# A change to a kernel

A Trainium2 kernel in raw Bass. Each change is traced through the code before it is run; then its result is given, and at the end why.

## The inputs

From the reference program:

~~~python
kernel_name = 'mk_vit_tower_cls_d2_tok_img1024_r4_f848ba'
~~~

The reference program's inputs, by name, type and shape:

~~~text
x: float32 [16, 3, 96, 96]
cls_tok: float32 [1, 1, 256]
L0_tok_W: float32 [256, 768]
L0_tok_b: float32 [256]
L0_tok_cls_token: float32 [1, 1, 256]
L0_tok_pos_embed: float32 [1, 37, 256]
L0_attn_Wq: float32 [256, 256]
L0_attn_Wk: float32 [256, 256]
L0_attn_Wv: float32 [256, 256]
L0_attn_Wo: float32 [256, 256]
L0_attn_lambda_q1: float32 [16]
L0_attn_lambda_k1: float32 [16]
L0_attn_lambda_q2: float32 [16]
L0_attn_lambda_k2: float32 [16]
L0_attn_ln_w: float32 [32]
L0_attn_ln_b: float32 [32]
L0_ffn_weight: float32 [256, 256]
L0_ffn_disha: float32 [64, 256]
L1_attn_q_proj: float32 [256, 256]
L1_attn_k_proj: float32 [256, 256]
L1_attn_v_proj: float32 [256, 256]
L1_attn_o_proj: float32 [256, 256]
L1_ffn_W_router: float32 [256, 4]
L1_ffn_W1: float32 [4, 256, 1024]
L1_ffn_b1: float32 [4, 1024]
L1_ffn_Wo: float32 [1024, 256]
L1_ffn_bo: float32 [256]
L1_ffn_ln_gamma: float32 [256]
L1_ffn_ln_beta: float32 [256]
~~~

## The kernel

This version passes the check below. Parts that the changes do not touch are left out, as marked.

~~~python
from contextlib import ExitStack
import math
import numpy as np
import concourse.bass as bass
from concourse import mybir
F32 = mybir.dt.float32
F32R = mybir.dt.float32r
BF16 = mybir.dt.bfloat16
ALU = mybir.AluOpType
ACT = mybir.ActivationFunctionType
AX = mybir.AxisListType.X
P = 128
B, CIN, IMG, PATCH = 16, 3, 96, 16
NP = IMG // PATCH
PD = CIN * PATCH * PATCH
S = NP * NP + 2
E = 256
EC = E // P
PC = PD // P
G = 2
GB = B // G
TT = 102
GT = 3
GN = GT * TT
NT = G * GT
N = G * GN
H0, D0 = 8, 16
H1, D1 = 16, 16
HC = H1 // EC
KT = 3
KC = -(-H1 // KT)
KR = KT * S
VW = D1 + 1
NX = 4
FF = 1024
FC = FF // P
PAIRS = B // 2
HALF = 64
LAMBDA_INIT = 0.8 - 0.6 * math.exp(-0.3 * 12)
RMS_EPS, LN_EPS, LN_EPS_OUT = 1e-8, 1e-5, 1e-12
SCALE0 = 1.0 / D0 ** 0.25
SCALE1 = 1.0 / D1 ** 0.5
MASKED = -1e30
NORMS = 5
NV = 4
ROWS = 3 + NP * NP + 1
PAIR_EARLY = {NT: 0, NT + 1: 1}
KEYS_EARLY = {(NT - 1, 0): (0, (0, 1, 2)), (NT - 1, 1): (0, (3, 4, 5)), (NT - 1, 2): (0, (6, 7)),
              (NT - 1, 3): (1, (0, 1, 2)), (NT - 1, 4): (1, (3, 4, 5, 6, 7))}
QK_LATE = {0: (0, 1), 1: (2, 3)}
KEYS_LATE = {1: 0, 2: 1}
def route_steps(slot):
    return [(i, slot - 2 * i) for i in reversed(range(GT)) if 0 <= slot - 2 * i < 4]
def pair_routes(p, half):
    return route_steps(2 * (p - PAIRS // G) + half) if p >= PAIRS // G else []
def tower_kernel(nc, patches, tok_w, rows, sel, wqkv, rope, lam, lnwb, wo0, wf, disha, wq1, wk1, wv1,
                 wo1, hmask, vmask, vones, causal, rowsel, ident_in, wr, w1, b1, low, wo2, tail, out):
    with ExitStack() as ctx:
        def sb(name, shape, dt=F32):
            return ctx.enter_context(nc.sbuf_tensor(name, shape, dt))
        def sem(name):
            return ctx.enter_context(nc.semaphore(name))
        bank = [ctx.enter_context(nc.psum_tensor(f"bank{i}", [P, 512], F32)) for i in range(8)]
# ... lines 64 to 81 left out
        low_sb = sb("low_sb", [2 * NX, 2])
        wo2_sb = sb("wo2_sb", [P, FC, E])
        tail_sb = sb("tail_sb", [P, 3 * E + NX])
        bo_sb = tail_sb[:, 0:E]
# ... lines 86 to 102 left out
        lnwb_s = sb("lnwb_s", [P, 2])
        pool_b = sb("pool_b", [P, FC * N])
        hT = pool_b[:, :].rearrange("p (c n) -> p c n", c=FC)
        patches_sb = pool_b[:, 0:PC * N].rearrange("p (t c n) -> p t c n", t=NT, c=PC)
        ms = sb("ms", [P, 2, 2, H0])
# ... lines 108 to 120 left out
        def sb_early(name, shape, dt=F32):
            return early.enter_context(nc.sbuf_tensor(name, shape, dt))
# ... lines 123 to 194 left out
        ot_done, ot_copied = sem("ot_done"), sem("ot_copied")
        logit_done, oh_ready, ohb_done = sem("logit_done"), sem("oh_ready"), sem("ohb_done")
        xm_ready, ohT_copied = sem("xm_ready"), sem("ohT_copied")
        w_hi_ready, w_lo_ready, b1_ready = sem("w_hi_ready"), sem("w_lo_ready"), sem("b1_ready")
        x3_split = sem("x3_split")
        ff_done, ff_ready, y_done = sem("ff_done"), sem("ff_ready"), sem("y_done")
        xbo_ready, hb_ready, yo_ready, y_taken = sem("xbo_ready"), sem("hb_ready"), sem("yo_ready"), sem("y_taken")
        def tile_cols(t):
            return slice(t * TT, (t + 1) * TT)
        def pair_cols(p, i):
            b = 2 * p + i
            at = (b // GB) * GN + (b % GB) * S
            return slice(at, at + S)
# ... lines 208 to 236 left out
        def _(pe):
            mm = nc.tensor.matmul
            def turn(k, t, src, psum, rows_=TT):
                for c in range(EC):
                    last = nc.tensor.transpose(psum[:, c * P:c * P + rows_], src[0:rows_, c * P:(c + 1) * P],
                                               ident[0:rows_, 0:rows_])
                last.then_inc(turned[k], 1)
            def project(t):
                pe.wait_ge(d_patch[t], 16)
                if t:
                    pe.wait_ge(h_ready, t)
                for c in range(PC):
                    mm(bank[2][0:TT, 0:E], patches_sb[:, t, c, :], tok_w_sb[:, c, :],
                       start=(c == 0), stop=False)
                mm(bank[2][0:TT, 0:E], sel_sb[:, tile_cols(t)], rows_sb[:, :],
                   start=False, stop=True).then_inc(proj_done, 1)
# ... lines 253 to 280 left out
            def to_ffn(t):
                pe.wait_ge(xn_ready[1], t + 1)
                turn(2, t, xn[:, t, :], bank[5])
                pe.wait_ge(copied[2], t + 1)
                pe.wait_ge(wo_added, t + 1)
                for c in range(EC):
                    last = mm(bank[3][0:TT, 0:E], xTf[:, c, :], wf_sb[:, c, :], start=(c == 0), stop=(c == EC - 1))
                last.then_inc(ffn_done, 1)
            def to_second(t):
                pe.wait_ge(xn_ready[2], t + 1)
                if t:
                    pe.wait_ge(copied[3], t)
                turn(3, t, xn[:, t, :], bank[6])
            def qk_unit(g, i, o):
                w, c_out = (wq1_sb, i) if i < EC else (wk1_sb, i - EC)
                if g and i == 0:
                    pe.wait_ge(copied[3], NT)
                if g and i >= EC:
                    pe.wait_ge(qk1_copied, EC + i + 1)
                for c in range(EC):
                    last = mm(o[:, 0:GN], w[:, c, c_out * P:(c_out + 1) * P],
                              x1T[:, c, g * GN:(g + 1) * GN], start=(c == 0), stop=(c == EC - 1))
                last.then_inc(qk1_done, 1)
            def values(p):
                pe.wait_ge(x3_ready, p + 1)
                if p:
                    pe.wait_ge(v1_copied, p)
                for i in range(2):
                    for c in range(EC):
                        last = mm(bank[7][0:KR, i * E:(i + 1) * E],
                                  x3[:, p % 2, i, c, :, :].rearrange("p j k -> p (j k)"), wv1_sb[:, c, :],
                                  start=(c == 0), stop=(c == EC - 1))
                last.then_inc(v1_done, 1)
            def scores(p):
                g = 2 * p // GB
                pe.wait_ge(qk1_copied, 2 * EC * (g + 1))
                if p:
                    pe.wait_ge(s1_sub, p)
                for c in range(EC):
                    o = bank[c][:, 0:HC * S]
                    mm(o, rowsel_sb[:, :], causal_sb[:, :].unsqueeze(1).to_broadcast([S, HC, S]),
                       start=True, stop=False, skip_group_check=True)
                    for i in range(2):
                        b = (2 * p + i) % GB
                        last = mm(bank[c][HALF * i:HALF * i + S, 0:HC * S], qT[:, g, c, b * S:(b + 1) * S],
                                  km[g][:, c, b, :, :], start=False, stop=(i == 1), skip_group_check=True)
                last.then_inc(s1_done, 1)
            def turn_probs(p):
                pe.wait_ge(p1_ready, p + 1)
                if p:
                    pe.wait_ge(pv_copied, p)
                else:
                    pe.wait_ge(ffn_added, NT)
                pf = prob[:, p % 2, :, :, :].rearrange("p c h k -> p (c h k)")
                for c in range(KC):
                    r = KR if c < KC - 1 else S
                    last = nc.tensor.transpose(bank[2 + c // 4][0:r, (c % 4) * P:(c % 4 + 1) * P],
                                               pf[:, c * KR:c * KR + r], ident[:, :])
                last.then_inc(pt_done, 1)
            def mix_values(p):
                pe.wait_ge(pt_copied_a, p + 1)
                pe.wait_ge(pt_copied_v, p + 1)
                pe.wait_ge(v1_copied, p + 1)
                for c in range(KC):
                    r, w = (KR, KT * VW) if c < KC - 1 else (S, VW)
                    at = (c % 4) * 2 * KT * VW
                    o = bank[2 + c // 4][0:HALF + S, at:at + 2 * KT * VW].rearrange("p (i w) -> p i w", i=2)
                    last = mm(o[:, :, 0:w], pT[0:r, p % 2, c, 0:HALF + S],
                              vb[0:r, p % 2, c, :, :, :].rearrange("p i j w -> p i (j w)")[:, :, 0:w],
                              start=True, stop=True)
                last.then_inc(pv_done, 1)
            def turn_mixed(p):
                pe.wait_ge(on_ready, p + 1)
                if p:
                    pe.wait_ge(ot_copied, p)
                for c in range(EC):
                    last = nc.tensor.transpose(bank[4][:, c * P:(c + 1) * P], on[:, p % 2, c * P:(c + 1) * P],
                                               ident[:, :])
                last.then_inc(ot_done, 1)
            def route(t, step_):
                if step_ == 0:
                    if t % GT == 0:
                        pe.wait_ge(ot_copied, (t // GT + 1) * PAIRS // G)
                        pe.wait_ge(qk1_copied, 2 * EC * G)
                    if t:
                        pe.wait_ge(copied[4], t)
                    for c in range(EC):
                        last = mm(bank[5][0:TT, 0:E], aT1[:, c, tile_cols(t)], wo1_sb[:, c, :],
                                  start=(c == 0), stop=(c == EC - 1))
                    last.then_inc(wo1_done, 1)
                elif step_ == 1:
                    pe.wait_ge(xn_ready[3], t + 1)
                    turn(4, t, xn[:, t, :], bank[5])
                elif step_ == 2:
                    pe.wait_ge(copied[4], t + 1)
                    if t:
                        pe.wait_ge(xm_ready, t)
                        pe.wait_ge(ohT_copied, t)
                    for c in range(EC):
                        last = mm(bank[6][0:TT, 0:NX], x3T[:, c, tile_cols(t)], wr_sb[:, c, :],
                                  start=(c == 0), stop=(c == EC - 1))
                    last.then_inc(logit_done, 1)
                else:
                    pe.wait_ge(oh_ready, t + 1)
                    for e in range(NX):
                        mm(bank[6][:, e * TT:(e + 1) * TT], oh[0:TT, t % 2, 0, e:e + 1].to_broadcast([TT, P]),
                           identb[0:TT, 0:TT], start=True, stop=True)
                    mm(bank[6][0:2 * NX, NX * TT:NX * TT + TT],
                       oh[0:TT, t % 2, :, :].rearrange("p a x -> p (a x)"), identb[0:TT, 0:TT],
                       start=True, stop=True).then_inc(ohb_done, 1)
            for s_, n in ((d_tok, 16), (d_rows, 16), (d_sel, 16)):
                pe.wait_ge(s_, n)
            project(0)
            project(1)
            pe.wait_ge(d_id, 16)
            pe.wait_ge(d_qkv, 16)
            for t in range(-1, NT + 2):
                if t in PAIR_EARLY:
                    scores(PAIR_EARLY[t])
                    values(PAIR_EARLY[t])
                if 1 <= t <= NT:
                    to_wo(t - 1)
                if t >= 2:
                    to_second(t - 2)
                if t == NT - 1:
                    pe.wait_ge(qkv_copied, 2 * NT)
                    qk_unit(0, EC + 1, bank[4])
                    qk_unit(0, 1, bank[0])
                if t + 1 < NT:
                    to_qkv(t + 1)
                if 2 <= t + 2 < NT:
                    project(t + 2)
                if 1 <= t <= NT:
                    to_ffn(t - 1)
                if t == NT - 2:
                    pe.wait_ge(d_l1, 16 * 8)
                    pe.wait_ge(copied[3], GT)
                    qk_unit(0, EC, bank[7])
                    qk_unit(0, 0, bank[2])
            for p in range(PAIRS):
                ahead = 1 <= p < PAIRS - 1
                if ahead:
                    scores(p + 1)
                turn_probs(p)
                if ahead:
                    values(p + 1)
                for i in QK_LATE.get(p, ()):
                    qk_unit(1, i, bank[5 + i % 2])
                if p:
                    turn_mixed(p - 1)
                for i, step_ in pair_routes(p, 0):
                    route(i, step_)
                mix_values(p)
                for i, step_ in pair_routes(p, 1):
                    route(i, step_)
            turn_mixed(PAIRS - 1)
            pe.wait_ge(d_w1, 32)
            def experts(g, f):
                n = g * FC + f
                cols = slice(g * GN, (g + 1) * GN)
                if f == 0:
                    pe.wait_ge(xm_ready, GT * (g + 1))
                    pe.wait_ge(ohT_copied, GT * (g + 1))
                if n >= 2:
                    pe.wait_ge(ff_ready, n - 1)
                if n == 0:
                    pe.wait_ge(b1_ready, 1)
                o = bank[n % 2][:, 0:GN]
                mm(o, b1_parts[:, f * P:(f + 1) * P], ohT[:, cols], start=True, stop=False)
                for w, x in ((w_hi, xm_hi), (w_hi, xm_lo), (w_lo, xm_hi)):
                    if w is w_hi:
                        pe.wait_ge(w_hi_ready, n + 1)
                    else:
                        pe.wait_ge(w_lo_ready, n + 1)
                    for e in range(NX):
                        for c in range(EC):
                            last = mm(o, w[:, n % 2, c * NX + e, :], x[:, c, e, cols], start=False,
                                      stop=(w is w_lo and e == NX - 1 and c == EC - 1))
                last.then_inc(ff_done, 1)
            def down(t):
                pe.wait_ge(ff_ready, FC * (t // GT + 1))
                if t >= 2:
                    pe.wait_ge(y_taken, t - 1)
                for f in range(FC):
                    last = mm(bank[2 + t % 2][0:TT, 0:E], hT[:, f, tile_cols(t)], wo2_sb[:, f, :],
                              start=(f == 0), stop=(f == FC - 1))
                last.then_inc(y_done, 1)
            for f in range(FC):
                experts(0, f)
                for i, step_ in route_steps(f):
                    route(GT + i, step_)
            for f in range(FC):
                experts(1, f)
                if f % 2 and f // 2 < GT:
                    down(f // 2)
            for t in range(GT, NT):
                down(t)
        @block.scalar
        def _(act):
            fn = nc.scalar.activation
            def turn_out(k, t, psum, dst, **affine):
                act.wait_ge(turned[k], t + 1)
                fn(dst, psum[:, 0:EC * P].rearrange("p (c n) -> p c n", c=EC)[:, :, 0:TT],
                   ACT.Identity if affine else ACT.Copy, **affine).then_inc(copied[k], 1)
            def h_copy(t):
                act.wait_ge(proj_done, t + 1)
                fn(h[0:TT, t, :], bank[2][0:TT, 0:E], ACT.Copy).then_inc(h_ready, 1)
            def qkv_out(t):
                act.wait_ge(qkv_done, t + 1)
                if t >= 1:
                    act.wait_ge(rope_ready, t)
                if t >= 2:
                    act.wait_ge(prodv_ready, t - 1)
                    act.wait_ge(att_ready, t - 1)
                fn(qk[0:TT, :], bank[0][0:TT, :], ACT.Copy).then_inc(qkv_copied, 1)
                fn(v0[0:TT, t % 2, :], bank[1][0:TT, 0:E], ACT.Copy).then_inc(qkv_copied, 1)
            def exps(t):
                act.wait_ge(s0_ready, t + 1)
                fn(s0[0:TT], s0[0:TT], ACT.Exp, scale=SCALE0).then_inc(p0_ready, 1)
            def squares(t):
                act.wait_ge(att_ready, t + 1)
                fn(attsq[0:TT, :], att[0:TT, :], ACT.Square).then_inc(sq_ready, 1)
            def queries_out(g, c, psum, n):
                act.wait_ge(qk1_done, n)
                fn(qT[:, g, c, :], psum[:, 0:GN], ACT.Copy).then_inc(qk1_copied, 1)
            def keys_out(g, c, psum, n, heads=range(HC)):
                act.wait_ge(qk1_done, n)
                src = psum[:, 0:GB * S].rearrange("p (b k) -> p b k", b=GB)
                for j in heads:
                    last = fn(km[g][:, c, :, j, :], src, ACT.Copy, scale=hmask_sb[:, j:j + 1])
                if HC - 1 in heads:
                    last.then_inc(qk1_copied, 1)
            def keys_late(c, heads):
                keys_out(1, c, bank[5 + c], 3 * EC + c + 1, heads)
            def keys_early(t, place):
                if (t, place) in KEYS_EARLY:
                    c, heads = KEYS_EARLY[t, place]
                    keys_out(0, c, bank[(7, 4)[c]], (1, 3)[c], heads)
            def probs(p):
                act.wait_ge(s1_sub, p + 1)
                x = prob[:, p % 2, :, :, :]
                fn(x, x, ACT.Exp, scale=SCALE1).then_inc(p1_ready, 1)
            def probs_out(p):
                act.wait_ge(pt_done, p + 1)
                if p >= 2:
                    act.wait_ge(pv_done, p - 1)
                fn(pT[:, p % 2, 0:4, :], bank[2][0:KR, :].rearrange("p (c n) -> p c n", c=4),
                   ACT.Copy).then_inc(pt_copied_a, 1)
            def mixed_out(p):
                act.wait_ge(pv_done, p + 1)
                if p >= 2:
                    act.wait_ge(on_ready, p - 1)
                for i in range(2):
                    rows_ = slice(HALF * i, HALF * i + S)
                    o = bank[2][rows_, 0:8 * KT * VW].rearrange("p (c i w) -> p c i w", c=4, i=2)
                    fn(oc[rows_, p % 2, 0:4 * KT, :].rearrange("p (c j) w -> p c (j w)", c=4), o[:, :, i, :], ACT.Copy)
                    at = i * KT * VW
                    fn(oc[rows_, p % 2, 4 * KT:5 * KT, :].rearrange("p j w -> p (j w)"),
                       bank[3][rows_, at:at + KT * VW], ACT.Copy)
                    at += 2 * KT * VW
                    last = fn(oc[rows_, p % 2, 5 * KT, :], bank[3][rows_, at:at + VW], ACT.Copy)
                last.then_inc(pv_copied, 1)
            def mixed_turned(p):
                act.wait_ge(ot_done, p + 1)
                at = pair_cols(p, 0).start
                fn(aT1[:, :, at:at + 2 * S].rearrange("p c (i n) -> p c i n", i=2),
                   bank[4][:, 0:EC * P].rearrange("p (c i n) -> p c i n", c=EC, i=2)[:, :, :, 0:S],
                   ACT.Copy).then_inc(ot_copied, 1)
            def route(t, step_):
                if step_ == 1:
                    turn_out(4, t, bank[5], x3T[:, :, tile_cols(t)])
                elif step_ == 3:
                    act.wait_ge(xm_ready, t + 1)
                    fn(ohT[:, tile_cols(t)], bank[6][0:2 * NX, NX * TT:NX * TT + TT], ACT.Copy).then_inc(ohT_copied, 1)
            def weights_up(n):
                if n >= 2:
                    act.wait_ge(ff_done, n - 1)
                f = n % FC
                fn(w_hi[:, n % 2, :, :], w1_sb[:, :, :, f * P:(f + 1) * P].rearrange("p c x n -> p (c x) n"),
                   ACT.Copy).then_inc(w_hi_ready, 1)
            h_copy(0)
            h_copy(1)
            for t in range(-1, NT + 2):
                if 1 <= t <= NT:
                    if t == 1:
                        act.wait_ge(dve_setup, 1)
                    turn_out(1, t - 1, bank[5], aT[:, :, :], scale=lnwb_s[:, 0:1], bias=lnwb_s[:, 1:2])
                keys_early(t, 0)
                if 0 <= t < NT:
                    exps(t)
                keys_early(t, 1)
                if t >= 2:
                    turn_out(3, t - 2, bank[6], x1T[:, :, tile_cols(t - 2)])
                keys_early(t, 2)
                if t in PAIR_EARLY:
                    probs(PAIR_EARLY[t])
                if t + 1 < NT:
                    turn_out(0, t + 1, bank[4], xT0[:, :, :])
                    qkv_out(t + 1)
                if t == -1:
                    act.wait_ge(s_lam, 1)
                    fn(lam_e[:, :], lam_e[:, :], ACT.Exp).then_inc(s_lame, 1)
                if 0 <= t < NT:
                    squares(t)
                keys_early(t, 3)
                if 2 <= t + 2 < NT:
                    h_copy(t + 2)
                if 1 <= t <= NT:
                    turn_out(2, t - 1, bank[5], xTf[:, :, :])
                keys_early(t, 4)
                if t == NT - 2:
                    queries_out(0, 0, bank[2], 2)
                elif t == NT - 1:
                    queries_out(0, 1, bank[0], 2 * EC)
            for p in range(PAIRS):
                probs_out(p)
                if 1 <= p < PAIRS - 1:
                    probs(p + 1)
                elif p:
                    act.wait_ge(d_w1, 32)
                    weights_up(0)
                for i in range(EC if p == 0 else 0):
                    queries_out(1, i, bank[5 + i], 2 * EC + i + 1)
                if p in KEYS_LATE:
                    keys_late(KEYS_LATE[p], range(HC // 2))
                if p:
                    mixed_turned(p - 1)
                for i, step_ in pair_routes(p, 0):
                    route(i, step_)
                mixed_out(p)
                if p in KEYS_LATE:
                    keys_late(KEYS_LATE[p], range(HC // 2, HC))
                for i, step_ in pair_routes(p, 1):
                    route(i, step_)
            mixed_turned(PAIRS - 1)
            def experts(g, f):
                n = g * FC + f
                act.wait_ge(ff_done, n + 1)
                fn(hT[:, f, g * GN:(g + 1) * GN], bank[n % 2][:, 0:GN], ACT.Gelu).then_inc(ff_ready, 1)
            for f in range(FC):
                weights_up(f + 1)
                experts(0, f)
                for i, step_ in route_steps(f):
                    route(GT + i, step_)
            for f in range(FC):
                if f + 1 < FC:
                    weights_up(FC + f + 1)
                experts(1, f)
        @block.vector
        def _(dve):
            tt, ts, red = nc.vector.tensor_tensor, nc.vector.tensor_scalar, nc.vector.tensor_reduce
            count = [0]
            r = slice(0, TT)
            def mark(ins):
                count[0] += 1
                ins.then_inc(s_v, 1)
                return count[0]
            def need(n):
                dve.wait_ge(s_v, n)
            def step(ins):
                need(mark(ins))
            def moments_1(k, t, src):
                return mark(nc.vector.bn_stats(stats[r, k, t, :], src))
            def moments_2(k, t, n):
                need(n)
                return mark(nc.vector.bn_aggr(mean[r, k, t, :], stats[r, k, t, :]))
            def moments_3(k, t, n, eps):
                need(n)
                ts(vare[r, k, t, :], mean[r, k, t, 1:2], eps, None, ALU.add).then_inc(var_ready[k], 1)
            def moments(k, t, src, eps):
                moments_3(k, t, moments_2(k, t, moments_1(k, t, src)), eps)
            def normed(k, t, src, dst):
                dve.wait_ge(rstd_ready[k], t + 1)
                ts(dst, src, mean[r, k, t, 0:1], rstd[r, k, t, :], ALU.subtract, ALU.mult).then_inc(xn_ready[k], 1)
            def prepare():
                dve.wait_ge(d_small, 16 * 7)
                step(tt(lam_p[:], lam_sb[:, :, 0, :], lam_sb[:, :, 1, :], ALU.mult))
                red(lam_e[:, :], lam_p[:], AX, ALU.add).then_inc(s_lam, 1)
                step(ts(lnwb_s[:, :], lnwb_sb[:, :], 1.0 - LAMBDA_INIT, None, ALU.mult))
                dve.wait_ge(s_lame, 1)
                step(tt(neg_lam[:], lam_e[:, 1:2], lam_e[:, 0:1], ALU.subtract))
                step(ts(neg_lam[:], neg_lam[:], -LAMBDA_INIT, None, ALU.add))
                nc.vector.memset(oc[:], 1.0).then_inc(dve_setup, 1)
            def halves(x):
                return x.rearrange("p (n a d) -> p n a d", n=H0, a=2)
            q, k_ = halves(qk_c[r, 0:E]), halves(qk_c[r, E:2 * E])
            av = att[r, :].rearrange("p (n e) -> p n e", n=H0)
            mx, sm, rc = (small[r, i] for i in range(3))
            def added(k, t, done, psum, gone):
                dve.wait_ge(done, t + 1)
                tt(h[r, t, :], h[r, t, :], psum[r, 0:E], ALU.add).then_inc(gone, 1)
                dve.wait_ge(gone, t + 1)
                moments(k, t, h[r, t, :], LN_EPS)
            def softmax_in(p):
                dve.wait_ge(s1_done, p + 1)
                if p >= 2:
                    dve.wait_ge(pt_done, p - 1)
                for c in range(EC):
                    sc = bank[c][:, 0:HC * S].rearrange("p (h k) -> p h k", h=HC)
                    m = smx[:, p % 2, c, :]
                    step(red(m, sc, AX, ALU.max))
                    last = tt(prob[:, p % 2, c], sc, m.unsqueeze(2).to_broadcast([P, HC, S]), ALU.subtract)
                last.then_inc(s1_sub, 1)
            def values(p):
                dve.wait_ge(v1_done, p + 1)
                if p >= 2:
                    dve.wait_ge(pv_done, p - 1)
                nf = KC - 1
                for i in range(2):
                    src = bank[7][0:KR, i * E:i * E + nf * KT * D1].rearrange("p (c j e) -> p c j e", c=nf, j=KT)
                    tt(vb[:, p % 2, 0:nf, i, :, 0:D1], src, vmask_sb[:, :, :].unsqueeze(1).to_broadcast([KR, nf, KT, D1]),
                       ALU.mult)
                    last = nc.vector.tensor_copy(vb[0:S, p % 2, nf, i, 0, 0:D1],
                                                 bank[7][0:S, i * E + nf * KT * D1:(i + 1) * E])
                last.then_inc(v1_copied, 1)
# ... lines 696 to 754 left out
                       .to_broadcast([TT, NV, 2 * D0, H0]), ALU.mult).then_inc(prodv_mine, 1)
                if before:
                    dve.wait_ge(wo_done, t)
                    tt(h[r, t - 1, :], h[r, t - 1, :], bank[3][r, 0:E], ALU.add).then_inc(wo_added, 1)
                if here:
                    dve.wait_ge(prodv_mine, t + 1)
                    red(av[:, 0:NV, :], prodv[r, 0:NV], AX, ALU.add)
                if before:
                    dve.wait_ge(wo_added, t)
                    moments(1, t - 1, h[r, t - 1, :], LN_EPS)
                if here:
                    dve.wait_ge(prodv_ready, t + 1)
                    red(av[:, NV:H0, :], prodv[r, NV:H0], AX, ALU.add).then_inc(att_ready, 1)
                if before:
                    normed(1, t - 1, h[r, t - 1, :], xn[r, t - 1, :])
                if after:
                    dve.wait_ge(qkv_copied, 2 * t + 4)
                    cos = rope_sb[r, t + 1, 0, :].unsqueeze(1).to_broadcast([TT, 4 * H0, D0])
                    turned_c = mark(tt(qk_c[r, :].rearrange("p (g d) -> p g d", d=D0),
                                       qk[r, :].rearrange("p (g d) -> p g d", d=D0), cos, ALU.mult))
                if here:
                    dve.wait_ge(sq_ready, t + 1)
                    step(red(ms[r, t % 2, 0, :], attsq[r, :].rearrange("p (n e) -> p n e", n=H0), AX, ALU.add))
                    ts(ms[r, t % 2, 0, :], ms[r, t % 2, 0, :], 1.0 / (2 * D0), RMS_EPS,
                       ALU.mult, ALU.add).then_inc(ms_ready, 1)
                if after:
                    need(turned_c)
                    dve.wait_ge(rope_s_ready, t + 2)
                    tt(qk_c[r, :], qk_c[r, :], qk_s[r, :], ALU.add).then_inc(rope_ready, 1)
                if after:
                    dve.wait_ge(rope_ready, t + 2)
            def probs_out(p):
                dve.wait_ge(pt_done, p + 1)
                nc.vector.tensor_copy(pT[:, p % 2, 4, :], bank[3][0:KR, 0:P])
                nc.vector.tensor_copy(pT[0:S, p % 2, 5, :], bank[3][0:S, P:2 * P]).then_inc(pt_copied_v, 1)
            def mixed(p):
                dve.wait_ge(pv_copied, p + 1)
                if p >= 2:
                    dve.wait_ge(ot_done, p - 1)
                if p:
                    dve.wait_ge(on_ready, p)
                step(nc.vector.reciprocal(orc[:, :], oc[:, p % 2, :, D1]))
                tt(on[:, p % 2, :].rearrange("p (h e) -> p h e", h=H1), oc[:, p % 2, :, 0:D1],
                   orc[:, :].unsqueeze(2).to_broadcast([P, H1, D1]), ALU.mult).then_inc(on_ready, 1)
            def route(t, step_):
                if step_ == 0:
                    added(3, t, wo1_done, bank[5], wo1_added)
                elif step_ == 1:
                    normed(3, t, h[r, t, :], xn[r, t, :])
                elif step_ == 2:
                    dve.wait_ge(logit_done, t + 1)
                    step(red(lmax[r, :], bank[6][r, 0:NX], AX, ALU.max))
                    step(nc.vector.scalar_tensor_tensor(out=lcand[r, :], in0=bank[6][r, 0:NX], scalar=lmax[r, :],
                                                        in1=tie_sb[r, :], op0=ALU.is_equal, op1=ALU.mult))
                    step(red(lmax[r, :], lcand[r, :], AX, ALU.max))
                    ts(oh[r, t % 2, 0, :], lcand[r, :], lmax[r, :], None, ALU.is_equal)
                    ts(oh[r, t % 2, 1, :], lcand[r, :], lmax[r, :], None, ALU.is_equal).then_inc(oh_ready, 1)
                    dve.wait_ge(oh_ready, t + 1)
                else:
                    dve.wait_ge(ohb_done, t + 1)
                    dve.wait_ge(x3_split, t + 1)
                    for x, src in ((xm_hi, x3_hi[:].bitcast(F32)), (xm_lo, x3_lo)):
                        for c in range(EC):
                            last = tt(x[:, c, :, tile_cols(t)],
                                      bank[6][:, 0:NX * TT].rearrange("p (x n) -> p x n", x=NX),
                                      src[:, t % 2, c, :].unsqueeze(1).to_broadcast([P, NX, TT]), ALU.mult)
                    last.then_inc(xm_ready, 1)
            def bias_parts():
                step(nc.vector.tensor_copy(b1_parts[:, :], b1_sb[:, :]))
                step(ts(b1_sb[:, :], b1_sb[:, :], low_sb[:, 0:1], None, ALU.mult))
                nc.vector.scalar_tensor_tensor(out=b1_parts[:, :], in0=b1_parts[:, :].bitcast(F32),
                                               scalar=low_sb[:, 1:2], in1=b1_sb[:, :],
                                               op0=ALU.mult, op1=ALU.add).then_inc(b1_ready, 1)
            def weights_low(n):
                dve.wait_ge(w_hi_ready, n + 1)
                f = n % FC
                tt(w_lo[:, n % 2, :, :], w1_sb[:, :, :, f * P:(f + 1) * P].rearrange("p c x n -> p (c x) n"),
                   w_hi[:, n % 2, :, :].bitcast(F32), ALU.subtract).then_inc(w_lo_ready, 1)
            dve.wait_ge(d_rope, 16)
            attend(-1)
            prepare()
            for t in range(NT + 2):
                attend(t)
            for p in range(PAIRS):
                ahead = 1 <= p < PAIRS - 1
                if ahead:
                    softmax_in(p + 1)
                if p == PAIRS // G:
                    dve.wait_ge(d_tail, 16)
                probs_out(p)
                if ahead:
                    values(p + 1)
                elif p:
                    weights_low(0)
                for i, step_ in pair_routes(p, 0):
                    route(i, step_)
                for i, step_ in pair_routes(p, 1):
                    if step_ == 1:
                        route(i, step_)
                mixed(p)
                if p == 2:
                    bias_parts()
                for i, step_ in pair_routes(p, 1):
                    if step_ == 3:
                        route(i, step_)
            def finish(t):
                dve.wait_ge(y_done, t + 1)
                dve.wait_ge(xbo_ready, t + 1)
                tt(y[r, t % 2, :], bank[2 + t % 2][r, 0:E], xbo[r, t % 2, :], ALU.add).then_inc(y_taken, 1)
                dve.wait_ge(y_taken, t + 1)
                moments(4, t, y[r, t % 2, :], LN_EPS_OUT)
                normed(4, t, y[r, t % 2, :], y[r, t % 2, :])
                dve.wait_ge(xn_ready[4], t + 1)
                step(tt(y[r, t % 2, :], y[r, t % 2, :], gamma_sb[r, :], ALU.mult))
                dve.wait_ge(hb_ready, t + 1)
                if t >= 2:
                    dve.wait_ge(d_out[t % 2], 16 * (t // 2))
                tt(yo[r, t % 2, :], y[r, t % 2, :], hb[r, t % 2, :], ALU.add).then_inc(yo_ready, 1)
                dve.wait_ge(yo_ready, t + 1)
            for f in range(FC):
                weights_low(f + 1)
                for i, step_ in route_steps(f):
                    route(GT + i, step_)
            for f in range(FC):
                if f + 1 < FC:
                    weights_low(FC + f + 1)
                if f % 2 == 0 and 2 <= f and f // 2 - 1 < GT:
                    finish(f // 2 - 1)
            for t in range(GT, NT):
                finish(t)
        @block.gpsimd
        def _(pool):
            tt = nc.gpsimd.tensor_tensor
            r = slice(0, TT)
            nc.gpsimd.memset(expo[:, :], -0.5).then_inc(s_p, 1)
            for g in range(G):
                nc.gpsimd.memset(aT1[:, :, g * GN + GB * S:(g + 1) * GN], 0.0)
            pool.wait_ge(d_id, 16)
            nc.gpsimd.tensor_copy(identb[:, :], ident[:, :])
            pool.wait_ge(d_small, 16 * 7)
            nc.gpsimd.tensor_copy(causal_sb[:, :], causal_f[:, :])
            nc.gpsimd.tensor_copy(rowsel_sb[:, :], rowsel_f[:, :])
            pool.wait_ge(d_w0, 32)
            tt(wf_sb[:], wf_sb[:], disha_sb[:, :].unsqueeze(1).to_broadcast([P, EC, E]), ALU.add).then_inc(s_setup, 1)
            pool.wait_ge(s_p, 1)
            def power(k, t):
                pool.wait_ge(var_ready[k], t + 1)
                tt(rstd[r, k, t, :], vare[r, k, t, :], expo[r, 0:1], ALU.pow).then_inc(rstd_ready[k], 1)
            q = qk_c[r, 0:E].rearrange("p (n a d) -> p n a d", n=H0, a=2)
            k_ = qk_c[r, E:2 * E].rearrange("p (n a d) -> p n a d", n=H0, a=2)
            def products(t):
                pool.wait_ge(rope_ready, t + 1)
                tt(prod[r, 1], q[:, :, 1, :].unsqueeze(2).to_broadcast([TT, H0, H0, D0]),
                   k_[:, :, 1, :].unsqueeze(1).to_broadcast([TT, H0, H0, D0]), ALU.mult).then_inc(prod1_ready, 1)
            def value_products(t):
                pool.wait_ge(amix_ready, t + 1)
                nv = H0 - NV
                tt(prodv[r, NV:H0], amix[r, NV:H0].unsqueeze(2).to_broadcast([TT, nv, 2 * D0, H0]),
                   v0[r, t % 2, :].rearrange("p (m e) -> p e m", m=H0).unsqueeze(1).to_broadcast([TT, nv, 2 * D0, H0]),
                   ALU.mult).then_inc(prodv_ready, 1)
            def rotary(t):
                pool.wait_ge(qkv_copied, 2 * t + 1)
                if t == 0:
                    pool.wait_ge(d_rope, 16)
                else:
                    pool.wait_ge(rope_ready, t)
                half = D0 // 2
                x = qk[r, :].rearrange("p (g a d) -> p g a d", a=2, d=half)
                xs = qk_s[r, :].rearrange("p (g a d) -> p g a d", a=2, d=half)
                for a in range(2):
                    sin = rope_sb[r, t, 1, a * half:(a + 1) * half].unsqueeze(1).to_broadcast([TT, 4 * H0, half])
                    last = tt(xs[:, :, a, :], x[:, :, 1 - a, :], sin, ALU.mult)
                last.then_inc(rope_s_ready, 1)
            def rms_power(t):
                pool.wait_ge(ms_ready, t + 1)
                tt(ms[r, t % 2, 1, :], ms[r, t % 2, 0, :], expo[r, 0:H0], ALU.pow).then_inc(rms_ready, 1)
            def repeat(p):
                if p % (PAIRS // G) == 0:
                    pool.wait_ge(copied[3], GT * (2 * p // PAIRS + 1))
                if p >= 2:
                    pool.wait_ge(v1_done, p - 1)
                for i in range(2):
                    for c in range(EC):
                        last = nc.gpsimd.tensor_copy(
                            x3[:, p % 2, i, c],
                            x1T[:, c, pair_cols(p, i)].unsqueeze(1).to_broadcast([P, KT, S]))
                last.then_inc(x3_ready, 1)
            def route(t, step_):
                if step_ == 0:
                    power(3, t)
                elif step_ == 1:
                    pool.wait_ge(copied[4], t + 1)
                    if t >= 2:
                        pool.wait_ge(xm_ready, t - 1)
                    nc.gpsimd.tensor_copy(x3_hi[:, t % 2], x3T[:, :, tile_cols(t)]).then_inc(s_p, 1)
                    pool.wait_ge(s_p, t + 2)
                    tt(x3_lo[:, t % 2], x3T[:, :, tile_cols(t)], x3_hi[:, t % 2].bitcast(F32),
                       ALU.subtract).then_inc(x3_split, 1)
            for t in range(-1, NT + 2):
                here, before, after = 0 <= t < NT, 1 <= t <= NT, t + 1 < NT
                if here:
                    products(t)
                if after:
                    power(0, t + 1)
                if t >= 2:
                    power(2, t - 2)
                if here:
                    value_products(t)
                if before:
                    power(1, t - 1)
                if after:
                    rotary(t + 1)
                if here:
                    rms_power(t)
                if t in (NT - 2, NT - 1):
                    repeat(t - (NT - 2))
            for p in range(PAIRS):
                if p + 2 < PAIRS:
                    repeat(p + 2)
                for half in range(2):
                    for i, step_ in pair_routes(p, half):
                        route(i, step_)
            pool.wait_ge(d_tail, 16)
            def residual(t):
                pool.wait_ge(xn_ready[3], t + 1)
                if t >= 2:
                    pool.wait_ge(yo_ready, t - 1)
                tt(xbo[r, t % 2, :], xn[r, t, :], bo_sb[r, :], ALU.add).then_inc(xbo_ready, 1)
                tt(hb[r, t % 2, :], h[r, t, :], beta_sb[r, :], ALU.add).then_inc(hb_ready, 1)
            for f in range(FC):
                for i, step_ in route_steps(f):
                    route(GT + i, step_)
            residual(0)
            residual(1)
            for t in range(NT):
                power(4, t)
                if t + 2 < NT:
                    residual(t + 2)
def rope_tables():
    inv = (1.0 / np.float32(10000.0) ** (np.arange(0, D0, 2, dtype=np.float32) / np.float32(D0))).astype(np.float32)
    slot = np.arange(N) % GN
    pos = (slot % S).astype(np.float32)
    f = pos[:, None] * inv[None, :]
    cos, sin = np.cos(f), np.sin(f)
    t = np.stack([np.concatenate([cos, cos], 1), np.concatenate([-sin, sin], 1)], 1).astype(np.float32)
    return np.ascontiguousarray(t.reshape(NT, TT, 2, D0).transpose(1, 0, 2, 3))
def kernel(x, cls_tok, L0_tok_W, L0_tok_b, L0_tok_cls_token, L0_tok_pos_embed, L0_attn_Wq, L0_attn_Wk,
           L0_attn_Wv, L0_attn_Wo, L0_attn_lambda_q1, L0_attn_lambda_k1, L0_attn_lambda_q2,
           L0_attn_lambda_k2, L0_attn_ln_w, L0_attn_ln_b, L0_ffn_weight, L0_ffn_disha, L1_attn_q_proj,
           L1_attn_k_proj, L1_attn_v_proj, L1_attn_o_proj, L1_ffn_W_router, L1_ffn_W1, L1_ffn_b1,
           L1_ffn_Wo, L1_ffn_bo, L1_ffn_ln_gamma, L1_ffn_ln_beta):
    from concourse import bacc
    from concourse.bass_utils import run_bass_kernel_spmd
    a = np.asarray
    def chunks(w):
        w = a(w)
        return np.ascontiguousarray(w.reshape(w.shape[0] // P, P, w.shape[1]).transpose(1, 0, 2))
    def tiled(v, reps):
        return np.concatenate([a(v)] * reps, axis=0)
    pt = a(x).reshape(B, CIN, NP, PATCH, NP, PATCH).transpose(0, 2, 4, 1, 3, 5).reshape(B, NP * NP, PD)
    slots = np.zeros((G, GN, PD), np.float32)
    for b in range(B):
        at = (b % GB) * S
        slots[b // GB, at + 2:at + S] = pt[b]
    patches = np.ascontiguousarray(slots.reshape(NT, TT, PC, P).transpose(3, 0, 2, 1))
    sel = np.zeros((ROWS, N), np.float32)
    for g in range(G):
        for n in range(GB * S):
            s = n % S
            for row in ([0], [1, 3], [2, 3 + s - 1])[min(s, 2)]:
                sel[row, g * GN + n] = 1.0
    rows = np.concatenate([a(cls_tok).reshape(1, E), a(L0_tok_cls_token).reshape(1, E),
                           a(L0_tok_b).reshape(1, E), a(L0_tok_pos_embed).reshape(S - 1, E)], 0)
    order = np.arange(E).reshape(2 * H0, D0 // 2, 2).transpose(0, 2, 1).reshape(E)
    wqkv = chunks(np.concatenate([a(L0_attn_Wq)[:, order], a(L0_attn_Wk)[:, order], a(L0_attn_Wv)], 1))
    lam = np.stack([a(L0_attn_lambda_q1), a(L0_attn_lambda_k1), a(L0_attn_lambda_q2), a(L0_attn_lambda_k2)])
    lam = np.ascontiguousarray(np.broadcast_to(lam.reshape(1, 2, 2, D0), (P, 2, 2, D0)))
    lnwb = np.stack([tiled(L0_attn_ln_w, P // (2 * D0)), tiled(L0_attn_ln_b, P // (2 * D0))], 1)
    part = np.arange(P)
    hmask = (part[:, None] // D1 == np.arange(HC)[None, :]).astype(np.float32)
    vmask = np.zeros((KR, KT, D1), np.float32)
    vones = np.zeros((KR, 2, KC, 2, KT, VW), np.float32)
    for j in range(KT):
        vmask[j * S:(j + 1) * S, j] = 1.0
        vones[j * S:(j + 1) * S, :, :, :, j, D1] = 1.0
    causal = np.where(np.tril(np.ones((S, S), bool)), 0.0, MASKED).astype(np.float32)
    rowsel = (part[None, :] % HALF == np.arange(S)[:, None]).astype(np.float32)
    w1 = np.ascontiguousarray(a(L1_ffn_W1).reshape(NX, EC, P, FF).transpose(2, 1, 0, 3))
    low = np.array([[0.0, 1.0]] * NX + [[1.0, -1.0]] * NX, np.float32)
    tie = np.arange(NX, 0, -1).astype(np.float32)
# ... lines 1045 to 1057 left out
    for name, v in arrays.items():
        v = np.ascontiguousarray(v)
        named[f"in_{name}"] = v
        args.append(nc.dram_tensor(f"in_{name}", v.shape, mybir.dt.from_np(v.dtype), kind="ExternalInput").ap())
    args.append(nc.dram_tensor("out_0", (N, E), F32, kind="ExternalOutput").ap())
# ... lines 1063 to 1067 left out
~~~

## The check

Each version is built for the chip and then run in the instruction-level simulator with its race detector on. The run must end, and the outputs must be finite and agree with the reference within bounds. A version can fail by a data race, a semaphore race, a deadlock, NaN or inf, wrong values, a read of memory that it has not written, or a refusal by the build. The simulator fills memory that was never written with NaN and refuses most reads of bytes that still belong to an earlier tile.

## Change 1, to the kernel above

~~~diff
--- before.py
+++ after.py
@@ -421,6 +421,8 @@
                 ahead = 1 <= p < PAIRS - 1
                 if ahead:
                     scores(p + 1)
+                for i, step_ in pair_routes(p - 1, 1):
+                    route(i, step_)
                 turn_probs(p)
                 if ahead:
                     values(p + 1)
@@ -431,9 +433,10 @@
                 for i, step_ in pair_routes(p, 0):
                     route(i, step_)
                 mix_values(p)
-                for i, step_ in pair_routes(p, 1):
-                    route(i, step_)
             turn_mixed(PAIRS - 1)
+            for i, step_ in pair_routes(PAIRS - 1, 1):
+                route(i, step_)
+            route(GT, 0)
             pe.wait_ge(d_w1, 32)
             def experts(g, f):
                 n = g * FC + f
@@ -467,7 +470,7 @@
                 last.then_inc(y_done, 1)
             for f in range(FC):
                 experts(0, f)
-                for i, step_ in route_steps(f):
+                for i, step_ in route_steps(f + 1):
                     route(GT + i, step_)
             for f in range(FC):
                 experts(1, f)
@@ -550,7 +553,7 @@
                 if step_ == 1:
                     turn_out(4, t, bank[5], x3T[:, :, tile_cols(t)])
                 elif step_ == 3:
-                    act.wait_ge(xm_ready, t + 1)
+                    act.wait_ge(ohb_done, t + 1)
                     fn(ohT[:, tile_cols(t)], bank[6][0:2 * NX, NX * TT:NX * TT + TT], ACT.Copy).then_inc(ohT_copied, 1)
             def weights_up(n):
                 if n >= 2:
@@ -593,6 +596,8 @@
                 elif t == NT - 1:
                     queries_out(0, 1, bank[0], 2 * EC)
             for p in range(PAIRS):
+                for i, step_ in pair_routes(p - 1, 1):
+                    route(i, step_)
                 probs_out(p)
                 if 1 <= p < PAIRS - 1:
                     probs(p + 1)
@@ -610,9 +615,9 @@
                 mixed_out(p)
                 if p in KEYS_LATE:
                     keys_late(KEYS_LATE[p], range(HC // 2, HC))
-                for i, step_ in pair_routes(p, 1):
-                    route(i, step_)
             mixed_turned(PAIRS - 1)
+            for i, step_ in pair_routes(PAIRS - 1, 1):
+                route(i, step_)
             def experts(g, f):
                 n = g * FC + f
                 act.wait_ge(ff_done, n + 1)
@@ -620,7 +625,7 @@
             for f in range(FC):
                 weights_up(f + 1)
                 experts(0, f)
-                for i, step_ in route_steps(f):
+                for i, step_ in route_steps(f + 1):
                     route(GT + i, step_)
             for f in range(FC):
                 if f + 1 < FC:
@@ -846,6 +851,9 @@
                     values(p + 1)
                 elif p:
                     weights_low(0)
+                for i, step_ in pair_routes(p - 1, 1):
+                    if step_ == 3:
+                        route(i, step_)
                 for i, step_ in pair_routes(p, 0):
                     route(i, step_)
                 for i, step_ in pair_routes(p, 1):
@@ -854,9 +862,9 @@
                 mixed(p)
                 if p == 2:
                     bias_parts()
-                for i, step_ in pair_routes(p, 1):
-                    if step_ == 3:
-                        route(i, step_)
+            for i, step_ in pair_routes(PAIRS - 1, 1):
+                route(i, step_)
+            route(GT, 0)
             def finish(t):
                 dve.wait_ge(y_done, t + 1)
                 dve.wait_ge(xbo_ready, t + 1)
@@ -873,7 +881,7 @@
                 dve.wait_ge(yo_ready, t + 1)
             for f in range(FC):
                 weights_low(f + 1)
-                for i, step_ in route_steps(f):
+                for i, step_ in route_steps(f + 1):
                     route(GT + i, step_)
             for f in range(FC):
                 if f + 1 < FC:
@@ -981,8 +989,8 @@
                     pool.wait_ge(yo_ready, t - 1)
                 tt(xbo[r, t % 2, :], xn[r, t, :], bo_sb[r, :], ALU.add).then_inc(xbo_ready, 1)
                 tt(hb[r, t % 2, :], h[r, t, :], beta_sb[r, :], ALU.add).then_inc(hb_ready, 1)
-            for f in range(FC):
-                for i, step_ in route_steps(f):
+            for slot in range(FC + 1):
+                for i, step_ in route_steps(slot):
                     route(GT + i, step_)
             residual(0)
             residual(1)
~~~

### Trace

1. The hunks in order.
 - PE pair loop: `pair_routes(p - 1, 1)` is issued after `scores(p + 1)`. It touches banks 5 and 6.
 - PE end of pairs: the half-1 routes after `mix_values(p)` go. After `turn_mixed(PAIRS - 1)` come `pair_routes(PAIRS - 1, 1)` and `route(GT, 0)`.
 - PE expert loop: `route_steps(f + 1)`.
 - ACT step 3: the wait changes from `xm_ready` to `ohb_done`. It guards a read of bank 6 and a write of `ohT`.
 - ACT pair loop: half-1 routes move to the head of the next pair, with a tail after `mixed_turned(PAIRS - 1)`.
 - ACT expert loop: `route_steps(f + 1)`.
 - DVE pair loop: step 3 of pair p-1 comes before the half-0 routes.
 - DVE tail: `pair_routes(PAIRS - 1, 1)` and `route(GT, 0)`.
 - DVE expert loop: `route_steps(f + 1)`.
 - Pool: slots 0 to 8.

2. Is each step issued exactly once? Pair slots: p=4 gives (0,0) then (0,1). p=5 gives (1,0),(0,2) then (1,1),(0,3). p=6 gives (2,0),(1,2) then (2,1),(1,3). p=7 gives (2,2) then (2,3). At p=0, `pair_routes(-1, 1)` is empty since -1 < 4. The unfiltered DVE tail yields only (2,3), and the in-loop filter `step_ == 1` takes nothing at p=7, so nothing is doubled. In the second group slot 0 is [(0,0)], which is the hoisted `route(GT, 0)`. Slots 1 to 7 follow at f=0..6, and slot 8 is empty. ACT has no work at step 0. Pool's slot 8 is empty too. All counts are complete.

3. Can the new PE order deadlock in the pairs? At p=5 PE issues `scores(6)` (needs `s1_sub` 6, from `softmax_in(5)` in DVE's p=4), then (0,1), which needs `xn_ready[3]` 1 from DVE's p=4. DVE's (0,0) needs `wo1_done` 1 from PE's p=4. ACT at the head of p=5 copies tile 0, giving `copied[4]` 1. PE's (1,0) and (0,2) then pass. Pool's (0,1) blocks on `copied[4]` 1, but `repeat(6)` came before it, so `values(6)` is fed.

4. Pair 6: PE (1,1) needs `xn_ready[3]` 2 from DVE's p=5. (0,3) needs `oh_ready` 1, also from p=5. DVE runs (0,3) before (2,0),(1,2), so `xm_ready` reaches 1 and ACT's `ohT_copied` reaches 1 before PE's (1,2) needs both. Pair 7: (2,1),(1,3) go the same way, and PE's (2,2) needs `xm_ready` 2 and `ohT_copied` 2, both produced earlier in that pair. DVE's `weights_low(0)` needs `w_hi_ready` 1, given by ACT after `probs_out(7)`. No cycle.

5. Tail: PE (2,3) needs `oh_ready` 3, from DVE's p=7. PE `route(3, 0)` needs `ot_copied` 8, given by ACT's `mixed_turned(7)`, and `copied[4]` 3. DVE's `route(3, 0)` then sees `wo1_done` 4, and Pool's `power(3, 3)` follows its (2,1). `experts(0, 0)` needs `xm_ready` 3 and `ohT_copied` 3, both given by tile 2's step 3. These waits can be met.

6. Expert loop: at f=0 PE's (3,1) needs `xn_ready[3]` 4. DVE gives it after `weights_low(1)`, which needs `w_hi_ready` 2 from ACT's `weights_up(1)`, with no ff wait at n=1. At f=1, `weights_up(2)` needs `ff_done` 1, then (4,0),(3,2) run. At f=2, (4,1),(3,3) run. The last, (5,3), falls at f=6, before `experts(1, 0)` needs `xm_ready` 6. It holds up.

7. Bank 5: step 0 writes, DVE's `added` reads, and PE's turn waits on `xn_ready[3]`, which follows that read. ACT's copy increments `copied[4]`, and the next step 0 waits for it. Every pair of engines stays ordered here. `oh` alternates on t%2: writing tile 2 needs `logit_done` 3, which comes after PE's tile-0 matmuls; the Trainium skill says matmuls complete in program order.

8. Bank 6 at step 3. PE writes columns 0 to 407 on 128 partitions and columns 408 to 509 on partitions 0 to 7, then increments `ohb_done` on the last matmul. DVE does:
 `dve.wait_ge(ohb_done, t + 1)`, `dve.wait_ge(x3_split, t + 1)`, then four `tensor_tensor` reads of `bank[6][:, 0:NX * TT]`, the last incrementing `xm_ready`.
 ACT now does:
 `act.wait_ge(ohb_done, t + 1)`, then reads `bank[6][0:2 * NX, NX * TT:NX * TT + TT]`.
 Do these overlap in bytes? No: columns 0-407 against 408-509. `ohT` and `xm_hi`/`xm_lo` are also separate tensors that are live at the same time, so no byte is both written and read.

9. Do they overlap in bank and quadrant? Yes: the bank has 512 columns, so both are in bank 6, and partitions 0-7 lie in quadrant 0, which DVE also reads. The Trainium skill's PSUM page says that ScalarE and VectorE reads of one bank × quadrant at once raise `PSUM_COLLISION`, read against read and at disjoint columns too, and can return wrong data.

10. Does anything else order them? Tile 0: ACT's copy is at the head of p=6 after (1,1)'s turn-out. DVE's products come after `probs_out(6)`, which waits `pt_done` 7. PE issues (0,3) before `turn_probs(6)`. ACT's copy needs only `ohb_done` 1. DVE has no wait on `ohT_copied`. ACT's next item, `probs_out(6)`, increments `pt_copied_a`, which DVE does not wait for before its products. `values(7)` waits `v1_done` 8, which PE gives without waiting on this ACT copy. No path runs from the ACT copy to DVE's reads, nor back.

11. Tile 2, in the tail: DVE finishes `mixed(7)`, ACT finishes `mixed_turned(7)`, PE issues (2,3), and both consumers are released by the same `ohb_done` 3. If `x3_split` 3 is already up, they start together. In the expert loop at (3,3), ACT goes through `experts(0, 2)` first, but `ff_done` 3 precedes `ohb_done` 4 on PE, so ACT can again be free when it lands. DVE's four reads of 408 columns each leave a long window. The old `xm_ready` wait was exactly what placed ACT after DVE.

12. Is the next writer of bank 6 safe? PE's step 2 waits both `xm_ready` and `ohT_copied`, so no write lands on either reader. `experts` also waits both. The lost ordering concerns only the two readers.

13. The hidden memory map of `ohT`, `w_hi` and `xm_hi` is not printed. The moved routes are later than before, except `route(GT, 0)`, whose buffers were already in use.

14. Weighing: step coverage, semaphore counts, deadlock and values come out intact. The one fault is ACT and DVE reading bank 6, quadrant 0, unordered for every routed tile, first at tile 0. Values in a simulator would stay right, so a bank conflict report is the expected first failure. The remaining doubt is whether a read-read pair at disjoint columns is reported.

Verdict before the run: it fails with a data race (chance of passing: 14 in 100).

### Result

The version failed with a data race.

~~~text
PsumBankConflict: PSUM bank conflict (core 0): DVE READ(bank6) and the earlier Activation READ(bank6) both use PSUM bank 6, partitions 0-31, and nothing orders them: the earlier instruction is Activation instruction #148 and engine DVE is only synchronized with Activation instructions through #146.
Prior Instruction I-1517 : ACT Activation wait:S[ohb_done]>=1 out=[dt.float32r@ohT_set:[[612, 8], [1, 102]]] in=[dt.float32@bank6_set+408:[[512, 8], [1, 102]], 0, 1, 0] func=ActivationFunctionType.Copy  update:S[ohT_copied]++1
Current Instruction I-2246 : DVE TensorTensor wait:S[x3_split]>=1 out=[dt.float32r@xm_hi_set:[[4896, 128], [612, 4], [1, 102]]] in=[dt.float32@bank6_set:[[512, 128], [1, 408]], dt.float32@x3_hi_set:[[408, 128], [0, 4], [1, 102]]] op=AluOpType.mult 
~~~

## Trying a fix

Steps 9 and 10 found this fault: Activation instruction #148 is tile 0's `ohT` copy, I-2246 the first `xm_hi` product; DVE is synchronized only through #146. Restoring `xm_ready` would deadlock pair 7 through `weights_low(0)`, so DVE must wait on `ohT_copied`.

~~~diff
--- before.py
+++ after.py
@@ -819,4 +819,5 @@
                     dve.wait_ge(ohb_done, t + 1)
                     dve.wait_ge(x3_split, t + 1)
+                    dve.wait_ge(ohT_copied, t + 1)
                     for x, src in ((xm_hi, x3_hi[:].bitcast(F32)), (xm_lo, x3_lo)):
                         for c in range(EC):
~~~

The copy's own increment now precedes all four products of each tile, so the two bank 6 reads are ordered. The copy needs only `ohb_done`, and at pair 7 it stands before `weights_up(0)`, so no cycle appears; the tail copy needs `mixed(7)`, which DVE has finished. `ohT_copied` rises once per tile, and PE's step 2 holds the next rise back. A second hidden conflict among the moved routes is the main remaining risk. Chance of passing: 88 in 100.

The patched version passed the check.

The run confirms that the added wait orders the two readers and leaves no deadlock; the patched version was not run on a chip. The patch cures the fault and gives up the freedom of DVE's products to start before ACT's copy. "DVE must wait on `ohT_copied`" is too strong: ACT could keep `xm_ready` if DVE's moved step 3 went above `weights_low(0)`; that was not run.

## Why change 1 failed

Reads by two engines of one PSUM bank and quadrant need an order even when they share no byte. The rule comes from the message, and the Trainium skill's PSUM page agrees. In the passing kernel, ACT's wait on `xm_ready` placed its copy after DVE's last product. A chip would be harmed whenever the two reads overlap in time (not run).

The trace in hindsight. The verdict before the run was right. Step 9 decided it, with step 8 giving the columns and step 10 showing that no semaphore path joins the two readers at tile 0.

Step 13 is false in "The moved routes are later than before, except `route(GT, 0)`". In the expert loops of PE, ACT and DVE, `route_steps(f + 1)` issues slots 1 to 7 at f=0 to 6, one trip earlier than before. This does not bear on the fault. The same step rests on left-out declarations for its memory-map remark.

Step 14 is false in "for every routed tile". For tile 1, ACT's copy at the head of p=7 comes before its `weights_up(0)`, and DVE waits for that `w_hi_ready` in `weights_low(0)` before its products, so that pair is ordered. Tile 0, the one reported, is not.

The result settles the doubt left in step 14: a read against a read at disjoint columns is reported.

To carry over. When a wait on one PSUM reader is relaxed to the producer's semaphore, check whether another engine reads or writes the same bank and 32-partition quadrant with nothing left to order the two accesses. Disjoint columns and read-only access do not make the pair safe.
